# A change to a kernel

A Trainium2 kernel in Tile. Each change is traced through the code before it is run; then its result is given, and at the end why.

## The inputs

From the reference program:

~~~python
kernel_name = 'mk_gnn_preln_d1_gnn_r8_8262ed'
_drawn_inputs = setup_inputs
def setup_inputs(seed: int=0):
    np.random.seed(seed)
    _w = jnp.asarray
    def _rec_inputs():
        import jax
        import jax.numpy as jnp
        _gk = jax.random.key(seed)
        x = -0.0002117 + 1 * jax.random.normal(jax.random.fold_in(_gk, 1), (6250, 512), jnp.float32)
        src = jax.random.randint(jax.random.fold_in(_gk, 2), (100000,), 0, 6250, jnp.int32)
        dst = jax.random.randint(jax.random.fold_in(_gk, 3), (100000,), 0, 6250, jnp.int32)
        _o = jnp.argsort(dst, stable=True)
        src = src[_o]
        dst = dst[_o]
        return (x, src, dst)
    x, src, dst = _rec_inputs()
    def _L0_gnn_setup():
        import jax, jax.numpy as jnp
        import numpy as np
        N = 6250
        E = 20000
        D = 512
        H = 512
        NEG_SLOPE = 0.01
        def _cheb_norm(src, dst, n):
            deg = jax.ops.segment_sum(jnp.ones((src.shape[0],), jnp.float32), src, num_segments=n)
            dinv = jnp.where(deg > 0, jax.lax.rsqrt(jnp.maximum(deg, 1.0)), 0.0)
            return -dinv[src] * dinv[dst]
        def _cheb_conv(x, src, dst, norm, W0, W1, b):
            def prop(h):
                return jax.ops.segment_sum(h[src] * norm[:, None], dst, num_segments=x.shape[0])
            out = x @ W0
            tx1 = prop(x)
            out = out + tx1 @ W1
            return out + b
        def _layer_norm(x, gamma, beta, eps=1e-05):
            mu = jnp.mean(x, axis=-1, keepdims=True)
            var = jnp.mean(jnp.square(x - mu), axis=-1, keepdims=True)
            return (x - mu) * jax.lax.rsqrt(var + eps) * gamma + beta
        key = jax.random.key(seed)
        ks = jax.random.split(key, 8)
        s_in = 1.0 / np.sqrt(D)
        s_h = 1.0 / np.sqrt(H)
        x = jax.random.normal(ks[0], (N, D), jnp.float32)
        edge_index = jax.random.randint(ks[1], (2, E), 0, N, dtype=jnp.int64)
        return {'x': x, 'W1_0': jax.random.normal(ks[2], (D, H), jnp.float32) * s_in, 'W1_1': jax.random.normal(ks[3], (D, H), jnp.float32) * s_in, 'b1': jnp.zeros((H,), jnp.float32), 'gamma': jnp.ones((H,), jnp.float32), 'beta': jnp.zeros((H,), jnp.float32), 'W2_0': jax.random.normal(ks[4], (H, H), jnp.float32) * s_h, 'W2_1': jax.random.normal(ks[5], (H, H), jnp.float32) * s_h, 'b2': jnp.zeros((H,), jnp.float32), 'edge_index': edge_index}
    _L0_gnn_all = _L0_gnn_setup()
    _L0_gnn_in = {k: v for k, v in _L0_gnn_all.items() if k in ('W1_0', 'W1_1', 'b1', 'gamma', 'beta', 'W2_0', 'W2_1', 'b2')}
    del _L0_gnn_all
    return {'x': x, 'src': src, 'dst': dst, 'L0_gnn_W1_0': _L0_gnn_in['W1_0'], 'L0_gnn_W1_1': _L0_gnn_in['W1_1'], 'L0_gnn_b1': _L0_gnn_in['b1'], 'L0_gnn_gamma': _L0_gnn_in['gamma'], 'L0_gnn_beta': _L0_gnn_in['beta'], 'L0_gnn_W2_0': _L0_gnn_in['W2_0'], 'L0_gnn_W2_1': _L0_gnn_in['W2_1'], 'L0_gnn_b2': _L0_gnn_in['b2']}
def setup_inputs(seed=0):
    import zlib
    import numpy as np
    out = dict(_drawn_inputs(seed))
    spreads = {'L0_gnn_b1': (0.0, 0.1),
     'L0_gnn_gamma': (1.0, 0.2),
     'L0_gnn_beta': (0.0, 0.1),
     'L0_gnn_b2': (0.0, 0.1)}
    factors = {}
    for name, (base, spread) in spreads.items():
        noise = np.random.default_rng([zlib.crc32(name.encode()), seed]).standard_normal(out[name].shape)
        drawn = base * np.exp(spread * noise) if base else spread * noise
        out[name] = jnp.asarray(drawn.astype(out[name].dtype))
    for name, factor in factors.items():
        out[name] = (out[name] * factor).astype(out[name].dtype)
    return out
~~~

## The kernel

This version passes the check below.

~~~python
import math
from contextlib import ExitStack
import concourse.bass as bass
import concourse.tile as tile
from concourse import mybir
from concourse._compat import with_exitstack
F32 = mybir.dt.float32
BF = mybir.dt.bfloat16
I32 = mybir.dt.int32
AF = mybir.ActivationFunctionType
OP = mybir.AluOpType
AX = mybir.AxisListType
DVE = mybir.EngineType.DVE
PE = mybir.EngineType.PE
POOL = mybir.EngineType.Pool
P = 128
EPS = 1e-5
SLOPE = 0.01
NO_NODE = 16384
LOADED = 8
Q = 32
NQ = P // Q
SPREAD = 3.2
def parts(r):
    return [(lo, hi) for lo, hi in ((0, r - r % 16), (r - r % 16, r)) if lo < hi]
def chunk_ranges(N, E):
    NC = -(-E // P)
    res = []
    for b in range(-(-N // P)):
        ends = [min(N, b * P + q * Q) for q in range(NQ + 1)]
        m = max(math.ceil(SPREAD * math.sqrt(E * (n / N) * (1 - n / N)) / P) for n in ends)
        res.append([(max(0, ends[q] * E // (N * P) - m),
                     min(NC, -(-ends[q + 1] * E // (N * P)) + m)) for q in range(NQ)])
    return res
@with_exitstack
def gnn_kernel(
    ctx: ExitStack,
    tc: tile.TileContext,
    x: bass.AP,
    src: bass.AP,
    dst: bass.AP,
    W1_0: bass.AP,
    W1_1: bass.AP,
    b1: bass.AP,
    gamma: bass.AP,
    beta: bass.AP,
    W2_0: bass.AP,
    W2_1: bass.AP,
    b2: bass.AP,
    out: bass.AP,
):
    nc = tc.nc
    N, D = x.shape
    E = src.shape[0]
    NB = -(-N // P)
    EP = 125
    EJ = E // EP
    assert EP * EJ == E and D % P == 0 and NB <= P and N < NO_NODE
    KD = D // P
    NC = -(-E // P)
    NG = -(-NC // P)
    TAIL = E % P
    ranges = chunk_ranges(N, E)
    NK = max(hi - lo for r in ranges for lo, hi in r)
    rows = [min(P, N - i * P) for i in range(NB)]
    const = ctx.enter_context(tc.tile_pool(name="const", bufs=1))
    dram = ctx.enter_context(tc.tile_pool(name="dram", bufs=1, space=bass.MemoryType.DRAM))
    def dup(ap, n):
        return bass.AP(tensor=ap.tensor, offset=ap.offset, ap=[[0, n], [1, ap.shape[0]]])
    tab = [dram.tile([NB * P, D], F32, name=f"tab{i}") for i in range(2)]
    h_tab = dram.tile([NB * P, D], F32, name="h_tab")
    ident = const.tile([P, P], F32, name="ident")
    iota_r = const.tile([P, P], F32, name="iota_r")
    ones = const.tile([P, P], F32, name="ones")
    eps = const.tile([P, 1], F32, name="eps")
    dinv = const.tile([P, NB], F32, name="dinv")
    ndinv = const.tile([P, NB], F32, name="ndinv")
    sdinv = const.tile([P, NB], F32, name="sdinv")
    rs_all = const.tile([P, NB], F32, name="rs_all")
    nb_all = const.tile([P, NB], F32, name="nb_all")
    bias1 = const.tile([P, D], F32, name="bias1")
    bias2 = const.tile([P, D], F32, name="bias2")
    gam = const.tile([P, D], F32, name="gam")
    bet = const.tile([P, D], F32, name="bet")
    sidx = const.tile([P, NG * P], I32, name="sidx")
    n_seen = const.tile([P, NQ * NB], F32, name="n_seen")
    w_sb = [const.tile([P, KD, D], F32, name=f"w{i}") for i in range(4)]
    diff = const.tile([P, P], F32, name="diff")
    dl_ps = ctx.enter_context(tc.tile_pool(name="dl_ps", bufs=1, space=bass.MemoryType.PSUM))
    dl = dl_ps.tile([P, NG * P], F32, name="dl")
    edges = ctx.enter_context(ExitStack())
    ep = edges.enter_context(tc.tile_pool(name="edges", bufs=1))
    src_i = ep.tile([EP, EJ], I32, name="src_i")
    nc.sync.dma_start(src_i, src.rearrange("(p j) -> p j", j=EJ))
    FG = NC // P - (E % (P * P) == 0)
    chunks = []
    for ids, fill, name in ((dst, NO_NODE, "dst_c"), (src, 0, "src_c")):
        t = ep.tile([P, NG, P], I32, name=name)
        nc.vector.memset(t[:, FG:, :], fill)
        nc.sync.dma_start(t[:, :FG, :], ids[: FG * P * P].rearrange("(g c e) -> c g e", c=P, e=P))
        whole = E // P - FG * P
        if whole:
            nc.sync.dma_start(t[:whole, FG, :],
                              ids[FG * P * P : (E // P) * P].rearrange("(c e) -> c e", e=P))
        if TAIL:
            nc.sync.dma_start(t[whole : whole + 1, FG, :TAIL],
                              ids[E - TAIL :].rearrange("(c e) -> c e", c=1))
        chunks.append(t)
    for t, w in zip(w_sb, (W1_1, W1_0, W2_1, W2_0)):
        nc.scalar.dma_start(t, w.rearrange("(k p) d -> p k d", p=P))
    for t, v in ((bias1, b1), (bias2, b2), (gam, gamma), (bet, beta)):
        nc.scalar.dma_start(t, dup(v, P))
    nc.gpsimd.iota(diff, pattern=[[1, P]], base=0, channel_multiplier=-1,
                   allow_small_or_imprecise_dtypes=True)
    nc.gpsimd.iota(iota_r, pattern=[[1, P]], base=0, channel_multiplier=0,
                   allow_small_or_imprecise_dtypes=True)
    nc.vector.tensor_single_scalar(ident, diff, 0.0, op=OP.is_equal)
    nc.vector.memset(ones, 1.0)
    nc.vector.memset(eps, EPS)
    nc.vector.memset(n_seen, 0.0)
    with tc.tile_pool(name="turn", bufs=1) as wp, tc.tile_pool(
        name="turn_ps", bufs=2, space=bass.MemoryType.PSUM
    ) as wps:
        for t, res in zip(chunks, (dl, sidx)):
            f = wp.tile([P, NG, P], F32, name="f", bufs=2)
            nc.vector.tensor_copy(f, t)
            for g in range(NG):
                if res is dl:
                    nc.tensor.transpose(dl[:, g * P : (g + 1) * P], f[:, g, :], ident)
                else:
                    fT = wps.tile([P, P], F32, name="fT")
                    nc.tensor.transpose(fT, f[:, g, :], ident)
                    nc.scalar.activation(sidx[:, g * P : (g + 1) * P], fT, AF.Copy)
    GJ = 16
    assert EJ % GJ == 0
    with tc.tile_pool(name="deg", bufs=1) as dp, tc.tile_pool(name="onehot", bufs=3) as ohp, tc.tile_pool(
        name="deg_ps", bufs=1, space=bass.MemoryType.PSUM
    ) as dps:
        iota_g = dp.tile([P, P, GJ], BF, name="iota_g")
        nc.gpsimd.iota(iota_g, pattern=[[1, P], [0, GJ]], base=0, channel_multiplier=0,
                       allow_small_or_imprecise_dtypes=True)
        half_i = dp.tile([EP, EJ], I32, name="half_i")
        s_lo = dp.tile([EP, EJ], BF, name="s_lo")
        s_hi = dp.tile([EP, EJ], BF, name="s_hi")
        nc.vector.tensor_single_scalar(half_i, src_i, P - 1, op=OP.bitwise_and)
        nc.vector.tensor_copy(s_lo, half_i)
        half_i2 = dp.tile([EP, EJ], I32, name="half_i2")
        nc.vector.tensor_single_scalar(half_i2, src_i, 7, op=OP.arith_shift_right)
        nc.vector.tensor_copy(s_hi, half_i2)
        deg = dps.tile([P, NB], F32, name="deg")
        for g in range(EJ // GJ):
            cols = slice(g * GJ, (g + 1) * GJ)
            lo = ohp.tile([EP, P, GJ], BF, name="lo")
            hi = ohp.tile([EP, NB, GJ], BF, name="hi")
            nc.vector.tensor_tensor(lo, s_lo[:, None, cols].to_broadcast([EP, P, GJ]),
                                    iota_g[:EP], op=OP.is_equal)
            nc.vector.tensor_tensor(hi, s_hi[:, None, cols].to_broadcast([EP, NB, GJ]),
                                    iota_g[:EP, :NB, :], op=OP.is_equal)
            for j in range(GJ):
                nc.tensor.matmul(deg, lo[:, :, j], hi[:, :, j], start=(g == 0 and j == 0),
                                 stop=(g == EJ // GJ - 1 and j == GJ - 1))
        root = dp.tile([P, NB], F32, name="root")
        some = dp.tile([P, NB], F32, name="some")
        nc.vector.tensor_scalar_max(root, deg, 1.0)
        nc.vector.tensor_single_scalar(some, deg, 0.0, op=OP.is_gt)
        nc.scalar.activation(root, root, AF.Sqrt)
        nc.vector.reciprocal(root, root)
        nc.vector.tensor_mul(dinv, root, some)
        nc.vector.tensor_scalar_mul(ndinv, dinv, -1.0)
        nc.vector.tensor_scalar_mul(sdinv, dinv, SLOPE)
    GB = 4
    with tc.tile_pool(name="t0", bufs=3) as pool:
        for i0 in range(0, NB, GB):
            g = [i for i in range(i0, min(NB, i0 + GB))]
            n = len(g)
            xt = pool.tile([P, GB, D], F32, name="xg")
            full = sum(rows[i] == P for i in g)
            if full:
                nc.sync.dma_start(xt[:, :full, :],
                                  x[i0 * P : (i0 + full) * P, :].rearrange("(i p) d -> p i d", p=P))
            if full < n:
                nc.vector.memset(xt[:, full:, :], 0.0)
                for lo, hi in parts(rows[g[-1]]):
                    nc.sync.dma_start(xt[lo:hi, full, :], x[g[-1] * P + lo : g[-1] * P + hi, :])
            st = pool.tile([P, GB, 6], F32, name="st")
            mv = pool.tile([P, GB, 2], F32, name="mv")
            for j in range(n):
                nc.vector.bn_stats(st[:, j, :], xt[:, j, :])
                nc.vector.bn_aggr(mv[:, j, :], st[:, j, :])
            sd = pool.tile([P, GB], F32, name="sd")
            nc.scalar.activation(sd[:, :n], mv[:, :n, 1], AF.Sqrt, bias=eps)
            rs = rs_all[:, i0 : i0 + n]
            nb = nb_all[:, i0 : i0 + n]
            nc.vector.reciprocal(rs, sd[:, :n])
            nc.vector.scalar_tensor_tensor(nb, mv[:, :n, 0], -1.0, rs, op0=OP.mult, op1=OP.mult)
            sc = pool.tile([P, 2, GB], F32, name="sc")
            nc.vector.tensor_mul(sc[:, 0, :n], rs, dinv[:, i0 : i0 + n])
            nc.vector.tensor_mul(sc[:, 1, :n], nb, dinv[:, i0 : i0 + n])
            t0 = pool.tile([P, GB, D], F32, name="t0")
            for j in range(n):
                nc.scalar.activation(t0[:, j, :], xt[:, j, :], AF.Relu, bias=sc[:, 1, j : j + 1],
                                     scale=sc[:, 0, j : j + 1])
            nc.sync.dma_start(tab[0][i0 * P : (i0 + n) * P, :].rearrange("(i p) d -> p i d", p=P),
                              t0[:, :n, :])
    edges.close()
    unseen = const.tile([1, 1], I32, name="unseen")
    usual_path(tc, locals())
    n_unseen = nc.values_load(unseen[0:1, 0:1], min_val=0, max_val=E,
                              skip_runtime_bounds_check_because="a count of edges")
    with tc.If(n_unseen > 0):
        general_path(tc, x, src, dst, bias1, bias2, gam, bet, w_sb, dinv, ndinv, ident, iota_r,
                     ones, eps, diff, out)
def usual_path(tc, have):
    nc = tc.nc
    (x, out, rows, tab, h_tab, sidx, dl, iota_r, w_sb, ident, eps, ones, dinv, ndinv, sdinv, rs_all, nb_all,
     bias1, bias2, gam, bet, n_seen, unseen, ranges, NK, N, E, D, NB, NC, KD) = (
        have[n] for n in ("x out rows tab h_tab sidx dl iota_r w_sb ident eps ones dinv ndinv sdinv rs_all "
                          "nb_all bias1 bias2 gam bet n_seen unseen ranges NK N E D NB NC KD").split())
    R = 44
    with ExitStack() as es:
        ring = es.enter_context(tc.tile_pool(name="ring", bufs=1))
        pool = es.enter_context(tc.tile_pool(name="main", bufs=2))
        psum = es.enter_context(tc.tile_pool(name="main_ps", bufs=2, space=bass.MemoryType.PSUM))
        zr = [ring.tile([P, D], F32, name=f"zr{i}") for i in range(R)]
        es.enter_context(tc.manual_schedule(engines={PE, POOL}))
        seen = 0
        def gather(layer, t):
            nc.gpsimd.indirect_dma_start(
                out=zr[t % R], out_offset=None, in_=tab[layer],
                in_offset=bass.IndirectOffsetOnAxis(ap=sidx[:, t : t + 1], axis=0))
        def transposed(h, tag):
            ps = psum.tile([P, KD, P], F32, name=f"{tag}_ps", bufs=1)
            for kc in range(KD):
                nc.tensor.transpose(ps[:, kc, :], h[:, kc * P : (kc + 1) * P], ident)
            hT = pool.tile([P, KD, P], F32, name=tag)
            return ps, hT
        def own(layer, b):
            r = rows[b]
            xt = pool.tile([P, D], F32, name="xt")
            if r < P:
                nc.vector.memset(xt, 0.0)
            for lo, hi in parts(r):
                nc.sync.dma_start(xt[lo:hi], x[b * P + lo : b * P + hi, :])
            h = pool.tile([P, D], F32, name="h")
            if layer == 0:
                nc.scalar.activation(h, xt, AF.Relu, bias=nb_all[:, b : b + 1], scale=rs_all[:, b : b + 1])
            else:
                nc.sync.dma_start(h, h_tab[b * P : (b + 1) * P, :])
            ps, hT = transposed(h, "hT")
            nc.scalar.activation(hT, ps, AF.Copy)
            if layer == 1 and b == NB - 1:
                nc.vector.tensor_add(xt, xt, bias2)
            return xt, hT
        def start_products(u_ps, hT, w0, kcs):
            for kc in kcs:
                nc.tensor.matmul(u_ps, hT[:, kc, :], w0[:, kc, :], start=(kc == 0), stop=False)
        def sums(layer, b):
            nonlocal seen
            rng = ranges[b]
            sel = pool.tile([P, NQ, NK, Q], F32, name="sel")
            node = pool.tile([P, NQ, Q], F32, name="node")
            nc.scalar.activation(node, iota_r.rearrange("p (q c) -> p q c", c=Q), AF.Copy, bias=float(b * P))
            n = rng[0][1] - rng[0][0]
            step = rng[1][0] - rng[0][0]
            if all(rng[q] == (rng[0][0] + q * step, rng[0][1] + q * step) for q in range(NQ)):
                dl0 = dl[:, rng[0][0] : rng[0][0] + 1]
                parts = [(sel[:, :, :n, :], node[:, :, None, :].to_broadcast([P, NQ, n, Q]),
                          bass.AP(tensor=dl0.tensor, offset=dl0.offset,
                                  ap=[dl0.ap[0], [step, NQ], [1, n], [0, Q]]))]
            else:
                parts = [(sel[:, q, : hi - lo, :], node[:, q, None, :].to_broadcast([P, hi - lo, Q]),
                          dl[:, lo:hi, None].to_broadcast([P, hi - lo, Q]))
                         for q, (lo, hi) in enumerate(rng)]
            for o, i, d in parts:
                nc.vector.tensor_tensor(o, d, i, op=OP.is_equal)
                if layer == 0:
                    held = pool.tile([P, NQ, NK, Q], BF, name="held")
                    nc.scalar.activation(held[:, : o.shape[1], : o.shape[2]] if len(o.shape) == 4
                                         else held[:, 0, : o.shape[1], :], o, AF.Copy,
                                         accum_out=n_seen[:, seen : seen + 1])
                    seen += 1
            ps = psum.tile([P, D], F32, name="ps")
            for s in range(NK):
                for q, (lo, hi) in enumerate(rng):
                    if lo + s < hi:
                        nc.tensor.matmul(ps[q * Q : (q + 1) * Q, :], sel[:, q, s, :], zr[(lo + s) % R],
                                         start=(s == 0), stop=(lo + s == hi - 1))
            agg = pool.tile([P, D], F32, name="agg")
            nc.scalar.activation(agg, ps, AF.Copy, scale=ndinv[:, b : b + 1])
            return agg
        def finish(layer, b, v, xt):
            if layer == 1:
                o = pool.tile([P, D], F32, name="o")
                if b < NB - 1:
                    nc.vector.tensor_add(v, v, bias2)
                nc.vector.tensor_add(o, v, xt)
                for lo, hi in parts(rows[b]):
                    nc.sync.dma_start(out[b * P + lo : b * P + hi, :], o[lo:hi])
                return
            nc.vector.tensor_add(v, v, bias1)
            st = pool.tile([P, 6], F32, name="st")
            mv = pool.tile([P, 2], F32, name="mv")
            nc.vector.bn_stats(st, v)
            nc.vector.bn_aggr(mv, st)
            sd = pool.tile([P, 1], F32, name="sd")
            nc.scalar.activation(sd, mv[:, 1:2], AF.Sqrt, bias=eps)
            rs = pool.tile([P, 1], F32, name="rs")
            nc.vector.scalar_tensor_tensor(v, v, mv[:, 0:1], gam, op0=OP.subtract, op1=OP.mult)
            nc.vector.reciprocal(rs, sd)
            nc.vector.scalar_tensor_tensor(v, v, rs, bet, op0=OP.mult, op1=OP.add)
            di = dinv[:, b : b + 1]
            t = pool.tile([P, D], F32, name="t")
            nc.scalar.activation(t, v, AF.Copy, scale=sdinv[:, b : b + 1])
            nc.vector.scalar_tensor_tensor(t, v, di, t, op0=OP.mult, op1=OP.max)
            nc.sync.dma_start(tab[1][b * P : (b + 1) * P, :], t)
            g = pool.tile([P, D], F32, name="g")
            nc.scalar.activation(g, v, AF.Copy, scale=SLOPE)
            nc.vector.tensor_tensor(g, v, g, op=OP.max)
            nc.sync.dma_start(h_tab[b * P : (b + 1) * P, :], g)
        for layer in range(2):
            w0, w1 = w_sb[2 * layer + 1], w_sb[2 * layer]
            t = 0
            for b in range(NB):
                ahead = ranges[b][0][0] + R
                assert max(hi for _, hi in ranges[b]) <= ahead
                while t < min(NC, ahead):
                    gather(layer, t)
                    t += 1
                if b == 0:
                    xt, hT = own(layer, 0)
                    u_ps = psum.tile([P, D], F32, name="u_ps")
                    start_products(u_ps, hT, w0, range(KD))
                if b + 1 < NB:
                    next_xt, hT = own(layer, b + 1)
                agg = sums(layer, b)
                if b + 1 < NB:
                    next_ps = psum.tile([P, D], F32, name="u_ps")
                    start_products(next_ps, hT, w0, range(KD // 2))
                aT_ps, aT = transposed(agg, "aT")
                nc.vector.tensor_copy(aT, aT_ps)
                if b + 1 < NB:
                    start_products(next_ps, hT, w0, range(KD // 2, KD))
                for kc in range(KD):
                    nc.tensor.matmul(u_ps, aT[:, kc, :], w1[:, kc, :], start=False, stop=(kc == KD - 1))
                finish(layer, b, u_ps, xt)
                xt, u_ps = next_xt, next_ps
            if layer == 0:
                total = pool.tile([P, 1], F32, name="total")
                nc.vector.tensor_reduce(total, n_seen, AX.X, OP.add)
                all_ps = psum.tile([P, KD, P], F32, name="aT_ps", bufs=1)
                nc.tensor.matmul(all_ps[0:1, 0, 0:1], total, ones[:, 0:1], start=True, stop=True)
                nc.vector.tensor_scalar(unseen, all_ps[0:1, 0, 0:1], -1.0, float(E), op0=OP.mult, op1=OP.add)
def general_path(tc, x, src, dst, bias1, bias2, gam, bet, w_sb, dinv, ndinv, ident, iota_r, ones, eps,
                 diff, out):
    ctx = ExitStack()
    nc = tc.nc
    N, D = x.shape
    E = src.shape[0]
    NB = -(-N // P)
    NC = -(-E // P)
    EP = 125
    EJ = E // EP
    KD = D // P
    NS = NC + NB - 1
    NG = -(-NS // P)
    TAIL = NC * P - E
    rows = [min(P, N - i * P) for i in range(NB)]
    const = ctx.enter_context(tc.tile_pool(name="g_const", bufs=1))
    dram = ctx.enter_context(tc.tile_pool(name="g_dram", bufs=1, space=bass.MemoryType.DRAM))
    z_tab = [dram.tile([N, D], F32, name=f"z_tab{i}") for i in range(2)]
    e_src = dram.tile([NC, P], I32, name="e_src")
    e_dst = dram.tile([NC, P], I32, name="e_dst")
    acc = const.tile([P, NB * D], F32, name="acc")
    dl = const.tile([P, NG * P], F32, name="dl_g")
    sidx = const.tile([P, NG * P], I32, name="sidx_g")
    brow = const.tile([1, NG * P], I32, name="brow")
    nc.vector.memset(acc[:, (NB - 1) * D :], 0.0)
    edges = ExitStack()
    ep = edges.enter_context(tc.tile_pool(name="g_edges", bufs=1))
    src_i = ep.tile([EP, EJ], I32, name="src_g")
    dst_i = ep.tile([EP, EJ], I32, name="dst_g")
    half_i = ep.tile([EP, EJ], I32, name="half_g")
    nc.sync.dma_start(src_i, src.rearrange("(p j) -> p j", j=EJ))
    nc.sync.dma_start(dst_i, dst.rearrange("(p j) -> p j", j=EJ))
    next_i = ep.tile([EP, 1], I32, name="next_i")
    nc.sync.dma_start(next_i[: EP - 1], dst[EJ:].rearrange("(p j) -> p j", j=EJ)[:, 0:1])
    dst_f = ep.tile([EP, EJ + 1], F32, name="dst_f")
    nc.vector.memset(dst_f[:, EJ:], float(NO_NODE))
    nc.vector.tensor_copy(dst_f[:, :EJ], dst_i)
    nc.vector.tensor_copy(dst_f[: EP - 1, EJ:], next_i[: EP - 1])
    counts = ep.tile([EP, NB + 2], F32, name="counts")
    scr = ep.tile([EP, EJ], F32, name="scr")
    nc.vector.memset(counts[:, 0:1], 0.0)
    nc.vector.memset(counts[:, NB : NB + 1], float(EJ))
    for b in range(1, NB):
        nc.vector.tensor_scalar(scr, dst_f[:, :EJ], float(b * P), None, op0=OP.is_lt, op1=OP.add,
                                accum_out=counts[:, b : b + 1])
    nc.vector.tensor_tensor(scr, dst_f[:, :EJ], dst_f[:, 1:], op=OP.is_gt)
    nc.vector.tensor_reduce(counts[:, NB + 1 :], scr, AX.X, OP.add)
    off = ep.tile([P, NB + 2], F32, name="off")
    cidx = ep.tile([P, NG], I32, name="cidx")
    b_lo = ep.tile([P, NG], F32, name="b_lo")
    unsorted = ep.tile([1, 1], I32, name="unsorted")
    with tc.tile_pool(name="step_ps", bufs=1, space=bass.MemoryType.PSUM) as sps:
        off_ps = sps.tile([P, NB + 2], F32, name="off_ps")
        nc.tensor.matmul(off_ps, ones[:EP, :], counts, start=True, stop=True)
        nc.vector.tensor_copy(off, off_ps)
        nc.vector.tensor_copy(unsorted, off[0:1, NB + 1 :])
        at = ep.tile([P, 2, NB], F32, name="at")
        at_i = ep.tile([P, 2, NB], I32, name="at_i")
        nc.vector.tensor_copy(at[:, 0, :], off[:, :NB])
        nc.vector.tensor_scalar_add(at[:, 1, :], off[:, 1 : NB + 1], -1.0)
        nc.vector.tensor_copy(at_i, at)
        at_s = ep.tile([P, 2, NB], I32, name="at_s")
        nc.vector.tensor_single_scalar(at_s, at_i, 7, op=OP.arith_shift_right)
        row = ep.tile([P, 2, NB], F32, name="row")
        nc.vector.tensor_copy(row, at_s)
        full = ep.tile([P, NB], F32, name="full")
        nc.vector.tensor_tensor(full, off[:, 1 : NB + 1], off[:, :NB], op=OP.is_gt)
        n_st = ep.tile([P, NB], F32, name="n_st")
        nc.vector.tensor_sub(n_st, row[:, 1, :], row[:, 0, :])
        nc.vector.scalar_tensor_tensor(n_st, n_st, 1.0, full, op0=OP.add, op1=OP.mult)
        ends = ep.tile([P, NB], F32, name="ends0")
        nc.vector.tensor_copy(ends, n_st)
        k = 1
        while k < NB:
            more = ep.tile([P, NB], F32, name=f"ends{k}")
            nc.vector.tensor_copy(more[:, :k], ends[:, :k])
            nc.vector.tensor_add(more[:, k:], ends[:, k:], ends[:, : NB - k])
            ends, k = more, 2 * k
        shift = ep.tile([P, NB], F32, name="shift")
        nc.vector.tensor_sub(shift, row[:, 0, :], ends)
        nc.vector.tensor_add(shift, shift, n_st)
        t_id = ep.tile([P, NG], F32, name="t_id")
        nc.gpsimd.iota(t_id, pattern=[[P, NG]], base=0, channel_multiplier=1,
                       allow_small_or_imprecise_dtypes=True)
        cmp = ep.tile([P, NG, NB], F32, name="cmp")
        wide = [P, NG, NB]
        nc.vector.tensor_tensor(cmp, ends[:, None, :].to_broadcast(wide),
                                t_id[:, :, None].to_broadcast(wide), op=OP.is_le)
        b_of = ep.tile([P, NG], F32, name="b_of")
        nc.vector.tensor_reduce(b_of, cmp, AX.X, OP.add)
        nc.vector.tensor_scalar_mul(b_lo, b_of, float(P))
        nc.vector.tensor_tensor(cmp, iota_r[:, None, :NB].to_broadcast(wide),
                                b_of[:, :, None].to_broadcast(wide), op=OP.is_equal)
        nc.vector.tensor_mul(cmp, cmp, shift[:, None, :].to_broadcast(wide))
        c_of = ep.tile([P, NG], F32, name="c_of")
        nc.vector.tensor_reduce(c_of, cmp, AX.X, OP.add)
        nc.vector.tensor_add(c_of, c_of, t_id)
        nc.vector.tensor_scalar_min(cidx, c_of, float(NC - 1))
        nc.vector.tensor_scalar_min(b_of, b_of, float(NB - 1))
        for g in range(NG):
            b_ps = sps.tile([1, P], F32, name="b_ps", bufs=2)
            nc.tensor.matmul(b_ps, b_of[:, g : g + 1], ident, start=True, stop=True)
            nc.vector.tensor_copy(brow[:, g * P : (g + 1) * P], b_ps)
    nc.sync.dma_start(e_src.rearrange("c e -> (c e)")[:E].rearrange("(p j) -> p j", j=EJ), src_i)
    nc.sync.dma_start(e_dst.rearrange("c e -> (c e)")[:E].rearrange("(p j) -> p j", j=EJ), dst_i)
    if TAIL:
        tail = ep.tile([1, 2, TAIL], I32, name="tail")
        nc.vector.memset(tail[:, 0, :], 0)
        nc.vector.memset(tail[:, 1, :], NO_NODE)
        nc.sync.dma_start(e_src[NC - 1 : NC, P - TAIL :], tail[:, 0, :])
        nc.sync.dma_start(e_dst[NC - 1 : NC, P - TAIL :], tail[:, 1, :])
    def layer_norm_stats(pool, v, r):
        st = pool.tile([P, 6], F32, name="st")
        mv = pool.tile([P, 2], F32, name="mv")
        nc.vector.bn_stats(st[:r], v)
        nc.vector.bn_aggr(mv[:r], st[:r])
        sd = pool.tile([P, 1], F32, name="sd")
        nc.scalar.activation(sd[:r], mv[:r, 1:2], AF.Sqrt, bias=eps[:r])
        rs = pool.tile([P, 1], F32, name="rs")
        nc.vector.reciprocal(rs[:r], sd[:r])
        return mv, rs
    def products(pool, psum, h, r, i, wz, wu, table, add):
        hT_ps = psum.tile([P, KD, P], F32, name="hT_ps")
        for kc in range(KD):
            nc.tensor.transpose(hT_ps[:, kc, :r], h[:r, kc * P : (kc + 1) * P], ident[:r, :r])
        hT = pool.tile([P, KD, P], F32, name="hT")
        nc.scalar.activation(hT[:, :, :r], hT_ps[:, :, :r], AF.Copy)
        z_ps = psum.tile([P, D], F32, name="z_ps")
        u_ps = psum.tile([P, D], F32, name="u_ps")
        for ps, w in ((z_ps, wz), (u_ps, wu)):
            for kc in range(KD):
                nc.tensor.matmul(ps[:r], hT[:, kc, :r], w[:, kc, :], start=(kc == 0), stop=(kc == KD - 1))
        z = pool.tile([P, D], F32, name="z")
        nc.scalar.activation(z[:r], z_ps[:r], AF.Copy, scale=dinv[:r, i : i + 1])
        nc.sync.dma_start(table[i * P : i * P + r, :], z[:r])
        nc.vector.tensor_add(acc[:r, i * D : (i + 1) * D], u_ps[:r], add)
    with tc.tile_pool(name="l1", bufs=2) as pool, tc.tile_pool(
        name="l1_ps", bufs=2, space=bass.MemoryType.PSUM
    ) as psum:
        for i, r in enumerate(rows):
            xt = pool.tile([P, D], F32, name="xt")
            nc.sync.dma_start(xt[:r], x[i * P : i * P + r, :])
            mv, rs = layer_norm_stats(pool, xt[:r], r)
            nb = pool.tile([P, 1], F32, name="nb")
            nc.vector.scalar_tensor_tensor(nb[:r], mv[:r, 0:1], -1.0, rs[:r], op0=OP.mult, op1=OP.mult)
            h = pool.tile([P, D], F32, name="h")
            nc.scalar.activation(h[:r], xt[:r], AF.Relu, bias=nb[:r], scale=rs[:r])
            products(pool, psum, h, r, i, w_sb[0], w_sb[1], z_tab[0], bias1[:r])
    n_off = nc.values_load(unsorted[0:1, 0:1], min_val=0, max_val=E,
                           skip_runtime_bounds_check_because="a count of edges")
    with tc.tile_pool(name="group", bufs=1) as gp, tc.tile_pool(
        name="group_ps", bufs=1, space=bass.MemoryType.PSUM
    ) as gps:
        with tc.If(n_off > 0):
            hi_f = gp.tile([EP, EJ], F32, name="hi_f")
            before = gp.tile([P, P], F32, name="before")
            place = gp.tile([P, NB], F32, name="place")
            nc.vector.tensor_single_scalar(half_i, dst_i, 7, op=OP.arith_shift_right)
            nc.vector.tensor_copy(hi_f, half_i)
            nc.vector.tensor_single_scalar(before, diff, 0.0, op=OP.is_gt)
            nc.vector.tensor_copy(place, off[:, :NB])
            with tc.For_i(0, EJ) as j:
                oh = gp.tile([EP, NB], F32, name="oh")
                nc.vector.tensor_tensor(oh, hi_f[:, bass.ds(j, 1)].to_broadcast([EP, NB]),
                                        iota_r[:EP, :NB], op=OP.is_equal)
                rank = gps.tile([P, NB], F32, name="rank")
                total = gps.tile([P, NB], F32, name="total")
                nc.tensor.matmul(rank, before[:EP, :], oh, start=True, stop=True)
                nc.tensor.matmul(total, ones[:EP, :], oh, start=True, stop=True)
                to = gp.tile([EP, NB], F32, name="to")
                nc.vector.tensor_add(to, rank[:EP], place[:EP])
                nc.vector.tensor_mul(to, to, oh)
                pos = gp.tile([EP, 1], F32, name="pos")
                nc.vector.tensor_reduce(pos, to, AX.X, OP.add)
                pos_i = gp.tile([EP, 1], I32, name="pos_i")
                nc.vector.tensor_copy(pos_i, pos)
                nc.vector.tensor_add(place, place, total)
                for tab, vals, name in ((e_src, src_i, "vs"), (e_dst, dst_i, "vd")):
                    v = gp.tile([EP, 1], I32, name=name)
                    nc.vector.tensor_copy(v, vals[:, bass.ds(j, 1)])
                    nc.gpsimd.indirect_dma_start(
                        out=tab.rearrange("c (e o) -> (c e) o", o=1),
                        out_offset=bass.IndirectOffsetOnAxis(ap=pos_i[:, :1], axis=0),
                        in_=v, in_offset=None)
    with tc.tile_pool(name="rows", bufs=3) as rp, tc.tile_pool(
        name="rows_ps", bufs=2, space=bass.MemoryType.PSUM
    ) as rps:
        for g in range(NG):
            cols = slice(g * P, (g + 1) * P)
            for tab, res in ((e_src, sidx), (e_dst, dl)):
                e_r = rp.tile([P, P], I32, name="e_r")
                nc.gpsimd.indirect_dma_start(
                    out=e_r, out_offset=None, in_=tab,
                    in_offset=bass.IndirectOffsetOnAxis(ap=cidx[:, g : g + 1], axis=0))
                e_f = rp.tile([P, P], F32, name="e_f")
                if res is dl:
                    nc.vector.tensor_scalar(e_f, e_r, b_lo[:, g : g + 1], None, op0=OP.subtract)
                else:
                    nc.vector.tensor_copy(e_f, e_r)
                eT = rps.tile([P, P], F32, name="eT")
                nc.tensor.transpose(eT, e_f, ident)
                nc.vector.tensor_copy(res[:, cols], eT)
    edges.close()
    def propagate(table, tag):
        with tc.tile_pool(name=f"p{tag}", bufs=4) as pool, tc.tile_pool(
            name=f"p{tag}_ps", bufs=4, space=bass.MemoryType.PSUM
        ) as psum:
            blocks = ()
            for t in range(NS):
                if t % LOADED == 0:
                    n = min(LOADED, NS - t)
                    _, blocks = nc.values_load_multi_w_load_instructions(
                        brow[0:1, t : t + n], engines=(DVE,), min_val=0, max_val=NB - 1,
                        skip_runtime_bounds_check_because="held to the last block above")
                b = blocks[t % LOADED]
                zr = pool.tile([P, D], F32, name="zr", bufs=12)
                nc.gpsimd.indirect_dma_start(
                    out=zr, out_offset=None, in_=table,
                    in_offset=bass.IndirectOffsetOnAxis(ap=sidx[:, t : t + 1], axis=0))
                sel = pool.tile([P, P], F32, name="sel")
                nc.vector.tensor_scalar(sel, iota_r, dl[:, t : t + 1], None, op0=OP.is_equal)
                ps = psum.tile([P, D], F32, name="ps")
                nc.tensor.matmul(ps, sel, zr, start=True, stop=True)
                block = acc[:, bass.ds(b * D, D)]
                nc.vector.scalar_tensor_tensor(block, ps, ndinv[:, bass.ds(b, 1)], block,
                                               op0=OP.mult, op1=OP.add)
    propagate(z_tab[0], 1)
    with tc.tile_pool(name="l2", bufs=3) as pool, tc.tile_pool(
        name="l2_ps", bufs=2, space=bass.MemoryType.PSUM
    ) as psum:
        for i, r in enumerate(rows):
            xt = pool.tile([P, D], F32, name="xt")
            nc.sync.dma_start(xt[:r], x[i * P : i * P + r, :])
            xb = pool.tile([P, D], F32, name="xb")
            nc.gpsimd.tensor_add(xb[:r], xt[:r], bias2[:r])
            v = acc[:r, i * D : (i + 1) * D]
            mv, rs = layer_norm_stats(pool, v, r)
            h = pool.tile([P, D], F32, name="h")
            nc.vector.scalar_tensor_tensor(h[:r], v, mv[:r, 0:1], gam[:r], op0=OP.subtract, op1=OP.mult)
            nc.vector.scalar_tensor_tensor(h[:r], h[:r], rs[:r], bet[:r], op0=OP.mult, op1=OP.add)
            nc.vector.scalar_tensor_tensor(h[:r], h[:r], SLOPE, h[:r], op0=OP.mult, op1=OP.max)
            products(pool, psum, h, r, i, w_sb[2], w_sb[3], z_tab[1], xb[:r])
    propagate(z_tab[1], 2)
    full_b = N // P
    STORE = 8
    for i in range(0, full_b, STORE):
        n = min(STORE, full_b - i)
        nc.sync.dma_start(
            out[i * P : (i + n) * P, :].rearrange("(i p) d -> p i d", p=P),
            acc[:, i * D : (i + n) * D].rearrange("p (i d) -> p i d", d=D))
    if full_b < NB:
        nc.sync.dma_start(out[full_b * P :, :], acc[: N - full_b * P, full_b * D :])
    ctx.close()
_INS = ['x', 'src', 'dst', 'L0_gnn_W1_0', 'L0_gnn_W1_1', 'L0_gnn_b1', 'L0_gnn_gamma', 'L0_gnn_beta',
        'L0_gnn_W2_0', 'L0_gnn_W2_1', 'L0_gnn_b2']
_OUTS = [((6250, 512), 'float32')]
def kernel(**inputs):
    import numpy as _np
    import concourse.bacc as _bacc
    import concourse.tile as _tile
    from concourse import mybir as _mybir
    from concourse.bass_utils import run_bass_kernel_spmd as _run
    nc = _bacc.Bacc("TRN2", target_bir_lowering=False, num_devices=1)
    arrays, args = {}, []
    for name in _INS:
        a = _np.ascontiguousarray(inputs[name])
        arrays[f"in_{name}_dram"] = a
        args.append(nc.dram_tensor(f"in_{name}_dram", a.shape, _mybir.dt.from_np(a.dtype), kind="ExternalInput").ap())
    for i, (shape, dtype) in enumerate(_OUTS):
        dt = _mybir.dt.from_np(_np.dtype(dtype))
        args.append(nc.dram_tensor(f"out_{i}_dram", shape, dt, kind="ExternalOutput").ap())
    with _tile.TileContext(nc) as tc:
        gnn_kernel(tc, *args)
    r = _run(nc, [arrays], core_ids=[0])
    got = tuple(r.results[0][f"out_{i}_dram"] for i in range(len(_OUTS)))
    return got[0]
~~~

## The check

Each version is built for the chip and then run in the instruction-level simulator with its race detector on. The run must end, and the outputs must be finite and agree with the reference within bounds. A version can fail by a data race, a semaphore race, a deadlock, NaN or inf, wrong values, a read of memory that it has not written, or a refusal by the build. The simulator fills memory that was never written with NaN and refuses most reads of bytes that still belong to an earlier tile. Tile gives a tile its slot at its first write; tiles of one tag take their slots in the order in which the code first writes them, while other ready work may be reordered; a deadlock over slots is found when the kernel is built. The race detector takes semaphore waits and drains, with what follows from them, as order. Queue order serves between TensorE's matmuls and transposes, except in the row-tile case below; on another engine it does not order a compute instruction's write after an earlier compute instruction's read, whatever the distance. It also counts as data races, when nothing orders them, two engines on one PSUM bank and 32-partition quadrant, reads included; two matmuls from different row tiles of one tiling mode into one bank and quadrant; and two Pool instructions in which different Q7 cores both read or both write the same 16 partitions, the cores being counted from each operand's start partition. A wait on an engine's compute instruction covers its earlier compute instructions. Most reads of SBUF or PSUM bytes last written under another tensor's name are refused, padding included.

## Change 1, to the kernel above

~~~diff
--- before.py
+++ after.py
@@ -92,11 +92,30 @@
     ep = edges.enter_context(tc.tile_pool(name="edges", bufs=1))
     src_i = ep.tile([EP, EJ], I32, name="src_i")
     nc.sync.dma_start(src_i, src.rearrange("(p j) -> p j", j=EJ))
+    groups, i = [], 0
+    while i < NB:
+        n = min(NB - i, 2 if not groups else 5 if len(groups) == 1 else 7)
+        groups.append((i, n))
+        i += n
+    xp = edges.enter_context(tc.tile_pool(name="xs", bufs=1))
+    xs = []
+    for i0, n in groups:
+        t = xp.tile([P, n, D], F32, name=f"xs{i0}")
+        full = sum(r == P for r in rows[i0 : i0 + n])
+        if full < n:
+            nc.gpsimd.memset(t[:, full:, :], 0.0)
+        if full:
+            nc.sync.dma_start(t[:, :full, :],
+                              x[i0 * P : (i0 + full) * P, :].rearrange("(i p) d -> p i d", p=P))
+        for lo, hi in parts(rows[i0 + n - 1]) if full < n else ():
+            at = (i0 + full) * P
+            nc.sync.dma_start(t[lo:hi, full, :], x[at + lo : at + hi, :])
+        xs.append(t)
     FG = NC // P - (E % (P * P) == 0)
     chunks = []
     for ids, fill, name in ((dst, NO_NODE, "dst_c"), (src, 0, "src_c")):
         t = ep.tile([P, NG, P], I32, name=name)
-        nc.vector.memset(t[:, FG:, :], fill)
+        nc.gpsimd.memset(t[:, FG:, :], fill)
         nc.sync.dma_start(t[:, :FG, :], ids[: FG * P * P].rearrange("(g c e) -> c g e", c=P, e=P))
         whole = E // P - FG * P
         if whole:
@@ -107,17 +126,99 @@
                               ids[E - TAIL :].rearrange("(c e) -> c e", c=1))
         chunks.append(t)
     for t, w in zip(w_sb, (W1_1, W1_0, W2_1, W2_0)):
-        nc.scalar.dma_start(t, w.rearrange("(k p) d -> p k d", p=P))
+        nc.sync.dma_start(t, w.rearrange("(k p) d -> p k d", p=P))
     for t, v in ((bias1, b1), (bias2, b2), (gam, gamma), (bet, beta)):
-        nc.scalar.dma_start(t, dup(v, P))
+        nc.sync.dma_start(t, dup(v, P))
+    LO = P // 2
+    HI = 2 * NB
+    GJ = 20
+    assert EJ % (2 * GJ) == 0
+    iota_g = ep.tile([P, HI, GJ], BF, name="iota_g")
+    nc.gpsimd.iota(iota_g, pattern=[[1, HI], [0, GJ]], base=0, channel_multiplier=0,
+                   allow_small_or_imprecise_dtypes=True)
     nc.gpsimd.iota(diff, pattern=[[1, P]], base=0, channel_multiplier=-1,
                    allow_small_or_imprecise_dtypes=True)
     nc.gpsimd.iota(iota_r, pattern=[[1, P]], base=0, channel_multiplier=0,
                    allow_small_or_imprecise_dtypes=True)
+    nc.gpsimd.memset(eps, EPS)
+    nc.gpsimd.memset(ones, 1.0)
+    nc.gpsimd.memset(n_seen, 0.0)
+    both = ep.tile([P, HI], F32, name="both")
+    with tc.tile_pool(name="deg", bufs=1) as dp, tc.tile_pool(name="onehot", bufs=2) as ohp, tc.tile_pool(
+        name="deg_ps", bufs=1, space=bass.MemoryType.PSUM
+    ) as dps:
+        s_lo = dp.tile([EP, EJ], BF, name="s_lo")
+        s_hi = dp.tile([EP, EJ], BF, name="s_hi")
+        half_i = dp.tile([EP, EJ], I32, name="half_i")
+        nc.vector.tensor_single_scalar(half_i, src_i, LO - 1, op=OP.bitwise_and)
+        nc.vector.tensor_copy(s_lo, half_i)
+        half_i2 = dp.tile([EP, EJ], I32, name="half_i2")
+        nc.vector.tensor_single_scalar(half_i2, src_i, 6, op=OP.arith_shift_right)
+        nc.vector.tensor_copy(s_hi, half_i2)
+        both_ps = dps.tile([P, 2 * HI], F32, name="both_ps")
+        for g in range(EJ // (2 * GJ)):
+            hot = []
+            for s, n, name in ((s_lo, LO, "lo"), (s_hi, HI, "hi")):
+                t = ohp.tile([EP, 2, n, GJ], BF, name=name)
+                nc.vector.tensor_tensor(
+                    t, s[:, g * 2 * GJ : (g + 1) * 2 * GJ].rearrange("p (s j) -> p s j", s=2)[:, :, None, :]
+                    .to_broadcast([EP, 2, n, GJ]),
+                    iota_g[:EP, None, :n, :].to_broadcast([EP, 2, n, GJ]), op=OP.is_equal)
+                hot.append(t.rearrange("p s n j -> p (s n) j"))
+            for j in range(GJ):
+                nc.tensor.matmul(both_ps, hot[0][:, :, j], hot[1][:, :, j], start=(g == 0 and j == 0),
+                                 stop=(g == EJ // (2 * GJ) - 1 and j == GJ - 1))
+        for k, c in ((slice(0, LO), slice(0, HI)), (slice(LO, P), slice(HI, 2 * HI))):
+            nc.vector.tensor_copy(both[k, :], both_ps[k, c])
+    nm_all = ep.tile([P, NB], F32, name="nm_all")
+    sq_all = ep.tile([P, NB], F32, name="sq_all")
+    with tc.tile_pool(name="stats", bufs=2) as sp:
+        sums = sp.tile([P, NB], F32, name="sums", bufs=1)
+        for (i0, n), t in zip(groups, xs):
+            for j in range(n):
+                junk = sp.tile([P, D], BF, name="junk")
+                nc.scalar.activation(junk, t[:, j, :], AF.Copy, accum_out=sums[:, i0 + j : i0 + j + 1])
+            nc.scalar.activation(nm_all[:, i0 : i0 + n], sums[:, i0 : i0 + n], AF.Copy, scale=-1.0 / D)
+            for j in range(n):
+                junk = sp.tile([P, D], BF, name="junk")
+                nc.scalar.activation(junk, t[:, j, :], AF.Square, bias=nm_all[:, i0 + j : i0 + j + 1],
+                                     accum_out=sq_all[:, i0 + j : i0 + j + 1])
+        nc.scalar.activation(rs_all, sq_all, AF.Sqrt, bias=eps, scale=1.0 / D)
+        nc.vector.reciprocal(rs_all, rs_all)
+        nc.vector.tensor_mul(nb_all, nm_all, rs_all)
     nc.vector.tensor_single_scalar(ident, diff, 0.0, op=OP.is_equal)
-    nc.vector.memset(ones, 1.0)
-    nc.vector.memset(eps, EPS)
-    nc.vector.memset(n_seen, 0.0)
+    with tc.tile_pool(name="fold", bufs=1) as dp, tc.tile_pool(
+        name="fold_ps", bufs=1, space=bass.MemoryType.PSUM
+    ) as dps:
+        fold = dp.tile([P, LO], F32, name="fold")
+        nc.vector.tensor_add(fold, ident[:, :LO], ident[:, LO:])
+        deg = dps.tile([P, NB], F32, name="deg")
+        halves = both.rearrange("p (b t) -> p t b", t=2)
+        for t in range(2):
+            nc.tensor.matmul(deg[t * LO : (t + 1) * LO, :], fold, halves[:, t, :], start=True, stop=True)
+        root = dp.tile([P, NB], F32, name="root")
+        some = dp.tile([P, NB], F32, name="some")
+        nc.vector.tensor_scalar_max(root, deg, 1.0)
+        nc.scalar.activation(root, root, AF.Sqrt)
+        nc.vector.tensor_single_scalar(some, deg, 0.0, op=OP.is_gt)
+        nc.vector.reciprocal(root, root)
+        nc.vector.tensor_mul(dinv, root, some)
+        nc.vector.tensor_scalar_mul(ndinv, dinv, -1.0)
+        nc.vector.tensor_scalar_mul(sdinv, dinv, SLOPE)
+        sc = dp.tile([P, 2, NB], F32, name="sc")
+        nc.vector.tensor_mul(sc[:, 0, :], rs_all, dinv)
+        nc.vector.tensor_mul(sc[:, 1, :], nb_all, dinv)
+        for (i0, n), t in zip(groups, xs):
+            for j in range(n):
+                i = i0 + j
+                if i % 2:
+                    nc.vector.tensor_scalar(t[:, j, :], t[:, j, :], sc[:, 0, i : i + 1], sc[:, 1, i : i + 1],
+                                            op0=OP.mult, op1=OP.add)
+                    nc.vector.tensor_scalar_max(t[:, j, :], t[:, j, :], 0.0)
+                else:
+                    nc.scalar.activation(t[:, j, :], t[:, j, :], AF.Relu, bias=sc[:, 1, i : i + 1],
+                                         scale=sc[:, 0, i : i + 1])
+            nc.sync.dma_start(tab[0][i0 * P : (i0 + n) * P, :].rearrange("(i p) d -> p i d", p=P), t)
     with tc.tile_pool(name="turn", bufs=1) as wp, tc.tile_pool(
         name="turn_ps", bufs=2, space=bass.MemoryType.PSUM
     ) as wps:
@@ -131,77 +232,6 @@
                     fT = wps.tile([P, P], F32, name="fT")
                     nc.tensor.transpose(fT, f[:, g, :], ident)
                     nc.scalar.activation(sidx[:, g * P : (g + 1) * P], fT, AF.Copy)
-    GJ = 16
-    assert EJ % GJ == 0
-    with tc.tile_pool(name="deg", bufs=1) as dp, tc.tile_pool(name="onehot", bufs=3) as ohp, tc.tile_pool(
-        name="deg_ps", bufs=1, space=bass.MemoryType.PSUM
-    ) as dps:
-        iota_g = dp.tile([P, P, GJ], BF, name="iota_g")
-        nc.gpsimd.iota(iota_g, pattern=[[1, P], [0, GJ]], base=0, channel_multiplier=0,
-                       allow_small_or_imprecise_dtypes=True)
-        half_i = dp.tile([EP, EJ], I32, name="half_i")
-        s_lo = dp.tile([EP, EJ], BF, name="s_lo")
-        s_hi = dp.tile([EP, EJ], BF, name="s_hi")
-        nc.vector.tensor_single_scalar(half_i, src_i, P - 1, op=OP.bitwise_and)
-        nc.vector.tensor_copy(s_lo, half_i)
-        half_i2 = dp.tile([EP, EJ], I32, name="half_i2")
-        nc.vector.tensor_single_scalar(half_i2, src_i, 7, op=OP.arith_shift_right)
-        nc.vector.tensor_copy(s_hi, half_i2)
-        deg = dps.tile([P, NB], F32, name="deg")
-        for g in range(EJ // GJ):
-            cols = slice(g * GJ, (g + 1) * GJ)
-            lo = ohp.tile([EP, P, GJ], BF, name="lo")
-            hi = ohp.tile([EP, NB, GJ], BF, name="hi")
-            nc.vector.tensor_tensor(lo, s_lo[:, None, cols].to_broadcast([EP, P, GJ]),
-                                    iota_g[:EP], op=OP.is_equal)
-            nc.vector.tensor_tensor(hi, s_hi[:, None, cols].to_broadcast([EP, NB, GJ]),
-                                    iota_g[:EP, :NB, :], op=OP.is_equal)
-            for j in range(GJ):
-                nc.tensor.matmul(deg, lo[:, :, j], hi[:, :, j], start=(g == 0 and j == 0),
-                                 stop=(g == EJ // GJ - 1 and j == GJ - 1))
-        root = dp.tile([P, NB], F32, name="root")
-        some = dp.tile([P, NB], F32, name="some")
-        nc.vector.tensor_scalar_max(root, deg, 1.0)
-        nc.vector.tensor_single_scalar(some, deg, 0.0, op=OP.is_gt)
-        nc.scalar.activation(root, root, AF.Sqrt)
-        nc.vector.reciprocal(root, root)
-        nc.vector.tensor_mul(dinv, root, some)
-        nc.vector.tensor_scalar_mul(ndinv, dinv, -1.0)
-        nc.vector.tensor_scalar_mul(sdinv, dinv, SLOPE)
-    GB = 4
-    with tc.tile_pool(name="t0", bufs=3) as pool:
-        for i0 in range(0, NB, GB):
-            g = [i for i in range(i0, min(NB, i0 + GB))]
-            n = len(g)
-            xt = pool.tile([P, GB, D], F32, name="xg")
-            full = sum(rows[i] == P for i in g)
-            if full:
-                nc.sync.dma_start(xt[:, :full, :],
-                                  x[i0 * P : (i0 + full) * P, :].rearrange("(i p) d -> p i d", p=P))
-            if full < n:
-                nc.vector.memset(xt[:, full:, :], 0.0)
-                for lo, hi in parts(rows[g[-1]]):
-                    nc.sync.dma_start(xt[lo:hi, full, :], x[g[-1] * P + lo : g[-1] * P + hi, :])
-            st = pool.tile([P, GB, 6], F32, name="st")
-            mv = pool.tile([P, GB, 2], F32, name="mv")
-            for j in range(n):
-                nc.vector.bn_stats(st[:, j, :], xt[:, j, :])
-                nc.vector.bn_aggr(mv[:, j, :], st[:, j, :])
-            sd = pool.tile([P, GB], F32, name="sd")
-            nc.scalar.activation(sd[:, :n], mv[:, :n, 1], AF.Sqrt, bias=eps)
-            rs = rs_all[:, i0 : i0 + n]
-            nb = nb_all[:, i0 : i0 + n]
-            nc.vector.reciprocal(rs, sd[:, :n])
-            nc.vector.scalar_tensor_tensor(nb, mv[:, :n, 0], -1.0, rs, op0=OP.mult, op1=OP.mult)
-            sc = pool.tile([P, 2, GB], F32, name="sc")
-            nc.vector.tensor_mul(sc[:, 0, :n], rs, dinv[:, i0 : i0 + n])
-            nc.vector.tensor_mul(sc[:, 1, :n], nb, dinv[:, i0 : i0 + n])
-            t0 = pool.tile([P, GB, D], F32, name="t0")
-            for j in range(n):
-                nc.scalar.activation(t0[:, j, :], xt[:, j, :], AF.Relu, bias=sc[:, 1, j : j + 1],
-                                     scale=sc[:, 0, j : j + 1])
-            nc.sync.dma_start(tab[0][i0 * P : (i0 + n) * P, :].rearrange("(i p) d -> p i d", p=P),
-                              t0[:, :n, :])
     edges.close()
     unseen = const.tile([1, 1], I32, name="unseen")
     usual_path(tc, locals())
~~~

### Trace

1. Hunks in order.
- Hunk 1: a new pool `xs` holds all of `x` in group tiles. It is filled by `nc.sync` DMAs and a GpSimd memset, and lives until `edges.close()`. The chunk fill memset moves to GpSimd.
- Hunk 2a: weight and bias DMAs move to `nc.sync`. `iota_g` becomes `[P, 98, 20]` bf16 in `ep`. The `eps`, `ones` and `n_seen` memsets move to GpSimd. New tile `both`.
- Hunk 2b: the degree count uses `LO = 64`, `HI = 98`, tags `lo` and `hi` at `bufs=2`, and PSUM `both_ps [P, 196]`.
- Hunk 2c: statistics move to ScalarE with `accum_out` into `sums` and `sq_all`, then `rs_all` and `nb_all`.
- Hunk 2d: `fold`, PSUM `deg`, `dinv`, `sc`, in-place ReLU on `xs`, store to `tab[0]`.
- Hunk 3: the old degree block and pool `t0` are removed.

2. Constants: N = 6250, NB = 49, last block 106 rows, EJ = 800, NC = 782, NG = 7, FG = 6, TAIL = 32. The assert holds, 800 % 40 = 0, giving 20 trips. The groups are (0,2), (2,5), (7,7), (14,7) … (42,7), summing to 49.

3. Loading `xs`. For group (42,7), `full` = 6, the memset covers `t[:, 6:, :]`, and `at` = 48·128 = 6144. `parts(106)` gives (0,96) and (96,106), so rows 6144..6250 are loaded, in bounds. Partitions 106..127 keep the zeros. The memset covers the bytes that both DMAs write, so Tile puts a wait between it and them. Names `xs{i0}` differ, so no slot is shared.

4. Does SBUF hold the whole of `x`? Bytes per partition:
- `const`: ident, iota_r, ones, diff 2048; eps 32; five `[P,49]` tiles 5·224 = 1120; four `[P,512]` tiles 8192; sidx 3584; n_seen 800; w_sb 32768; unseen 32. Total 48576.
- `edges`: src_i 3200, two chunk tiles 7168, iota_g 3920 (3936 padded), both 416, nm_all and sq_all 448. Total 15168.
- `xs`: 49·2048 = 100352.
- `deg`: 1600 + 1600 + 3200 + 3200 = 9600.
- `onehot`: lo 2·64·20·2 = 5120, hi 2·98·20·2 = 7840, two slots each, 25920.

The peak is 199616. The Trainium skill, "SBUF — State Buffer", gives about 208 KiB usable, which leaves about 13,200 bytes. The pools `stats`, `fold` and `turn` (7168) open after `deg` and `onehot` close and are smaller.

5. PSUM. `dl` is 896 fp32, two banks. `both_ps` is 784 bytes, one bank, and within the 512-column limit. `deg` takes one bank and `fT` two. The total of these tiles stays under eight even with no reuse.

6. One-hot operands. The first input has dims [125, 2, n (step 0), 20], the second [125, 2 (step 0), n, 20]: partition plus three free dims, both starting at partition 0. Values reach 63 and 6249 >> 6 = 97, which are exact in bf16, and `iota_g` holds 0..97. The rearrange `(s n)` merges because the s step n·20 equals n times the n step 20. So `hot[0][:, :, j]` is [125, 128] with step 20 and `hot[1][:, :, j]` is [125, 196].

7. Does the product count degrees? The entry `both_ps[(s,l), (s',h)]` sums lo[p,s,l,j]·hi[p,s',h,j]. For s = s' both factors belong to the same edge, column g·40 + s·20 + j. Trip g = 0 covers columns 0..39, g = 10 covers 400..439, g = 19 covers 760..799. The cross blocks pair different edges and are dropped: the copies take `[0:64, 0:98]` and `[64:128, 98:196]`. `start` is set only at g = 0, j = 0, on a matmul that writes all 128 partitions. The two copies fill every byte of `both`, each starting input and output on the same partition, 0 or 64.

8. Slots of `lo` and `hi`. Trip 2 takes the slot of trip 0 after its 20 matmuls, which need only trip 0's two VectorE writes. The release depends on earlier work only, so no cycle forms. The same holds for `junk`: each tile has one ScalarE writer and no reader.

9. The fold. `fold[p, m]` = 1 for p = m or p = m + 64. Both inputs are slices of `ident` from partition 0, and `ident` is written on the line above. Node = 64·h + l with h = 2b + t, so node = 128b + 64t + l. `halves[:, t, b]` is column 2b + t. Then `deg[64t + m, b]` = both[m, 2b+t] + both[m+64, 2b+t], the degree of node 128b + 64t + m. This is the layout that `dinv[:, b]` had before. Node 6249 gives h = 97, b = 48, t = 1, l = 41, partition 105.

10. Can the two `start=True` matmuls in one bank disturb each other? The Trainium skill, "PSUM — Partial Sum Buffer", states that the first matmul clears bits over the bank only on the quadrants it writes. These write quadrants 0–1 and 2–3, and neither accumulates. Both contract over rows 0..127, so they are column tiles of one row tile, ordered by the TensorE queue. The output start 64 is an allowed tile position. The moving operand has step 2 in fp32, element aligned. Only VectorE reads `deg`; the `Sqrt` between those reads touches SBUF `root`.

11. Statistics. `sums[:, i]` is the fp32 row sum. The Trainium skill, "ScalarE activation tables: per-element evaluation and per-set limits", says the accumulator adds the fp32 results, so the bf16 `junk` costs no precision. `nm_all` = −sum/512, and `Square` with that bias gives (x − mean)². `Sqrt(sq/512 + eps)` and the reciprocal give rs, and `nb_all` = −mean·rs, matching the removed block. The `Copy` calls carry no pointer bias.

12. Does `accum_out` read its target, since `sums` and `sq_all` get no memset? The instruction adds into the engine's accumulator and writes the result to the column. The memset of `n_seen` has another cause: `tensor_reduce(total, n_seen, ...)` reads all 196 columns, while `seen` advances by one for each evenly stepped block and leaves columns unwritten. Here every column 0..48 is written once before `nm_all` or the `Sqrt` reads it. The ScalarE read-after-write chains are tile dependencies, so Tile supplies the waits.

13. Padding rows. A zero row gives sum 0, sq 0, rs = 1/√1e-5, finite, and nb = 0. Their degree is 0, so `some` = 0, `dinv` = 0 and the stored row is 0.

14. In-place ReLU. Odd i computes max(x·sc0 + sc1, 0) on VectorE with two fp32 pointer scalars, and even i computes the same on ScalarE. `sc` derives from `rs_all`, whose `Sqrt` reads all of `sq_all`, so a wait on it covers every earlier ScalarE read of `t`. Input and output coincide exactly, with no shifted overlap. The store reads all of `t`; group (42,7) writes rows 5376..6272 = NB·P. `own` reloads `x` from DRAM, so nothing needs the overwritten values.

15. GpSimd neighbours. The memsets and iotas read nothing, and each output starts at partition 0, so each Q7 core writes its own 16 partitions. The `n_seen` memset precedes ScalarE's accumulator writes as a cross-engine tile dependency. The chunk memset precedes the DMAs that write group `FG` of the same tile.

16. Removed blocks. Their products `dinv`, `ndinv`, `sdinv`, `rs_all`, `nb_all` and `tab[0]` are all rewritten before `usual_path`. The names fetched from `locals()` are unchanged. Pools close in reverse order, `xs` before `edges`.

17. Weighing. No step led to a fault. SBUF is about 13,200 bytes under the limit. The riskiest new access is the read of `sums` and `sq_all` without a memset, closed by `accum_out=sums[:, i0 + j : i0 + j + 1]` and its twin writing each column first. Next comes the pair of matmuls into `deg[t * LO : (t + 1) * LO, :]`, closed by their disjoint quadrants. The version is expected to pass.

Verdict before the run: it passes the check (chance of passing: 77 in 100).

### Result

The version passed the check. It also gave the right result on a Trainium2 chip.

## Why change 1 passed

A near version failed with a data race:

~~~text
PsumBankConflict: PSUM bank conflict (core 0): PE WRITE(deg_866) and the earlier PE WRITE(deg_866) both use PSUM bank 2, partitions 0-31, and nothing orders them: the earlier instruction is PE instruction #801 and engine PE is only synchronized with PE instructions through #800. PSUM collision: two Tensor Engine matmuls from different row tiles (stationary operands at SBUF partitions 0 and 64, tiling mode 64x128) write the same PSUM bank quadrant (partitions 0-127 and 0-127) without ordering. The PE array runs different row tiles of one tiling mode concurrently; on trn2 this is NRT error 1004 (PSUM_COLLISION) at 4 or more fp32 columns per matmul and silently wrong sums at 1-2 columns.
[cut]
~~~

From that version to this one:

~~~diff
--- before.py
+++ after.py
@@ -144,5 +144,5 @@
     nc.gpsimd.memset(ones, 1.0)
     nc.gpsimd.memset(n_seen, 0.0)
-    both = ep.tile([P, 2 * HI], F32, name="both")
+    both = ep.tile([P, HI], F32, name="both")
     with tc.tile_pool(name="deg", bufs=1) as dp, tc.tile_pool(name="onehot", bufs=2) as ohp, tc.tile_pool(
         name="deg_ps", bufs=1, space=bass.MemoryType.PSUM
@@ -169,5 +169,6 @@
                 nc.tensor.matmul(both_ps, hot[0][:, :, j], hot[1][:, :, j], start=(g == 0 and j == 0),
                                  stop=(g == EJ // (2 * GJ) - 1 and j == GJ - 1))
-        nc.vector.tensor_copy(both, both_ps)
+        for k, c in ((slice(0, LO), slice(0, HI)), (slice(LO, P), slice(HI, 2 * HI))):
+            nc.vector.tensor_copy(both[k, :], both_ps[k, c])
     nm_all = ep.tile([P, NB], F32, name="nm_all")
     sq_all = ep.tile([P, NB], F32, name="sq_all")
@@ -190,12 +191,10 @@
         name="fold_ps", bufs=1, space=bass.MemoryType.PSUM
     ) as dps:
-        turned = dp.tile([P, P], F32, name="turned")
-        nc.vector.tensor_copy(turned[:, :LO], ident[:, LO:])
-        nc.vector.tensor_copy(turned[:, LO:], ident[:, :LO])
+        fold = dp.tile([P, LO], F32, name="fold")
+        nc.vector.tensor_add(fold, ident[:, :LO], ident[:, LO:])
         deg = dps.tile([P, NB], F32, name="deg")
-        halves = both.rearrange("p (s b t) -> p s t b", s=2, t=2)
-        for i, (k, s, t, m) in enumerate(((slice(0, LO), 0, 0, ident), (slice(LO, P), 1, 0, turned),
-                                          (slice(0, LO), 0, 1, turned), (slice(LO, P), 1, 1, ident))):
-            nc.tensor.matmul(deg, m[k, :], halves[k, s, t, :], start=(i == 0), stop=(i == 3))
+        halves = both.rearrange("p (b t) -> p t b", t=2)
+        for t in range(2):
+            nc.tensor.matmul(deg[t * LO : (t + 1) * LO, :], fold, halves[:, t, :], start=True, stop=True)
         root = dp.tile([P, NB], F32, name="root")
         some = dp.tile([P, NB], F32, name="some")
~~~

The tightest place is the fold of `both` into `deg`, a `[P, NB]` tile in one PSUM bank. The near version folded with four matmuls, `nc.tensor.matmul(deg, m[k, :], halves[k, s, t, :], ...)`, where `k` alternates between `slice(0, LO)` and `slice(LO, P)`. Each contracts over 64 rows, with the stationary operand at partition 0 or 64, and each writes all 128 partitions of `deg`. The message names this: "different row tiles (stationary operands at SBUF partitions 0 and 64, tiling mode 64x128)", first met on bank 2, partitions 0-31.

The rule is in the message: different row tiles of one tiling mode must not write one bank and quadrant at once, and TensorE queue order does not separate them. With 49 columns per matmul, the message's rule gives error 1004 on a chip (not run).

The passing version keeps only the diagonal blocks, `both[k, :]` from `both_ps[k, c]`, and sums the halves inside the contraction with `fold = ident[:, :LO] + ident[:, LO:]`. The line that keeps it right is `nc.tensor.matmul(deg[t * LO : (t + 1) * LO, :], fold, halves[:, t, :], start=True, stop=True)`. Both matmuls take 128 rows from partition 0, so they share one row tile. They write partitions 0-63 and 64-127, disjoint quadrants, so neither `start=True` clears the other's bits.

The trace in hindsight. Step 10 decided it: it tested the two matmuls into `deg` for row tiles and for quadrants, the risk that the near version's message shows. Steps 7 and 9 established the layout of `both` and `deg`.

Step 12 rested on a guess that `accum_out` does not read its target, and step 17 ranked that above the `deg` pair. Step 4 rested on assumed padding and on closed pools being reused. The simulator pass shows that `sums` and `sq_all` need no memset for the check and that the pools fit; it does not confirm the byte count itself. The chip gave the right result for these inputs.

To carry over. When a change splits a product into several matmuls that write one PSUM tile, check the start partition and row count of each stationary operand. Matmuls from different row tiles of one tiling mode must not share a bank and quadrant on queue order alone, while 128-row matmuls into disjoint output quadrants may share a bank.
